# A change to a kernel

A Trainium2 kernel in Tile for eight cores. Each change is traced through the code before it is run; then its result is given, and at the end why.

## The inputs

From the reference program:

~~~python
kernel_name = 'mk_vit_tower_d1_tok_img256_r4_be659f'
~~~

The reference program's inputs, by name, type and shape, before any split over the cores:

~~~text
x: bfloat16 [16, 64, 128, 64]
L0_tok_W: bfloat16 [64, 1152]
L0_attn_Wk: bfloat16 [64, 64]
L0_attn_Wq: bfloat16 [64, 64]
L0_attn_Wv: bfloat16 [64, 64]
L0_attn_Wlr: bfloat16 [64, 1]
L0_attn_blr: bfloat16 [1]
L0_attn_Ws: bfloat16 [2, 64, 64]
L0_attn_bs: bfloat16 [2, 64]
L0_ffn_gate_w: bfloat16 [64, 16]
L0_ffn_gate_b: bfloat16 [16]
L0_ffn_w1: bfloat16 [16, 64, 128]
L0_ffn_w2: bfloat16 [16, 64, 128]
L0_ffn_w3: bfloat16 [16, 128, 64]
~~~

## The kernel

This version passes the check below.

~~~python
import math
import ml_dtypes
import numpy as np
from concourse import mybir
BF = mybir.dt.bfloat16
F16 = mybir.dt.float16
F32 = mybir.dt.float32
ACT = mybir.ActivationFunctionType
OP = mybir.AluOpType
ENG = mybir.EngineType
LR = 0.001
WD = 0.01
EPS_ADAM = 1e-8
LN_EPS = 1e-5
GSCALE = (2.0 / 64.0) * 0.1 * 0.5
NE = 16
NU = 2 * NE
NSEL = 4
def input_shard_spec():
    return {"x": (("core_a", "core_b", "hbm"), None, None, None)}
C_ID, C_CEN, C_J, C_DFT, C_TIE, C_END = 0, 128, 256, 384, 400, 416
def _consts():
    c = np.zeros((128, C_END), np.float32)
    c[:, C_ID : C_ID + 128] = np.eye(128)
    blk = np.kron(np.eye(2), np.ones((64, 64))) / 64.0
    c[:, C_CEN : C_CEN + 128] = np.eye(128) - blk
    c[:, C_J : C_J + 128] = blk
    for g in range(2):
        for f in range(9):
            for p in range(16):
                ang = 2.0 * math.pi * f * p / 16.0
                c[64 * g + f, C_DFT + p] = math.cos(ang) / 4.0
                c[64 * g + 9 + f, C_DFT + p] = -math.sin(ang) / 4.0
    c[:, C_TIE : C_TIE + 16] = -np.arange(16) * 2.0**-20
    return c.astype(np.float16)
def _sel():
    c = np.zeros((32, NSEL, 128), np.float32)
    for e in range(NSEL):
        for b in range(2):
            c[16 * b + e, e, 64 * b : 64 * b + 64] = 1.0
    return c.reshape(32, -1).astype(np.float16)
def kernel(tc, ins, outs):
    nc = tc.nc
    out = outs[0]
    x = ins["x"]
    W = ins["L0_tok_W"]
    Ws = ins["L0_attn_Ws"]
    consts_d = nc.inline_tensor(_consts(), name="consts_tab")
    sel_d = nc.inline_tensor(_sel(), name="sel_tab")
    V, S, P, T = nc.vector, nc.scalar, nc.gpsimd, nc.tensor
    H = [slice(0, 512), slice(512, 1024)]
    HALF = [slice(0, 64), slice(64, 128)]
    with (
        tc.sbuf_pool(name="const", bufs=1) as cp,
        tc.sbuf_pool(name="work", bufs=1) as wp,
        tc.sbuf_pool(name="rot", bufs=2) as rp,
        tc.manual_schedule(engines={ENG.PE, ENG.Activation, ENG.DVE, ENG.Pool}),
    ):
        def ct(shape, name, dt=BF):
            return cp.tile(shape, dt, name=name)
        wt = ct([128, 32, 64], "wt")
        cst = ct([128, C_END], "cst", F16)
        S.dma_start(out=cst[:], in_=consts_d[:, :])
        for g in range(2):
            nc.sync.dma_start(
                out=wt[64 * g : 64 * g + 18, :, :],
                in_=W[32 * g : 32 * g + 32, :].rearrange("d (r c) -> r d c", c=64),
            )
        xt = ct([128, 136, 64], "xt")
        xv = x.rearrange("b c t v -> (b c) t v")
        cuts = [0, 40, 72, 104, 128]
        for a, b in zip(cuts[:-1], cuts[1:]):
            nc.sync.dma_start(out=xt[:, a:b, :], in_=xv[:, a:b, :])
        wc = ct([128, 5, 64], "wc")
        wlr = ct([128, 1], "wlr")
        bsc = ct([128, 2], "bsc")
        blr = ct([128, 1], "blr")
        gw = ct([128, 16], "gw")
        gb = ct([128, 16], "gb")
        for b in range(2):
            S.dma_start(out=wc[HALF[b], 0, :], in_=ins["L0_attn_Wk"][:, :])
        S.preload_act_table_set("natural_log_exp_and_others")
        bdw = ct([128, 5, 128], "bdw")
        junk = ct([128, 512], "junk")
        V.memset(junk[:].bitcast(mybir.dt.uint32), 0)
        P.memset(bdw[:], 0.0)
        for b in range(2):
            P.dma_start(out=wc[HALF[b], 3:5, :], in_=Ws.rearrange("l d e -> d l e"))
        for b in range(2):
            P.dma_start(out=wlr[HALF[b], :], in_=ins["L0_attn_Wlr"][:, :])
        for b in range(2):
            P.dma_start(out=wc[HALF[b], 2, :], in_=ins["L0_attn_Wv"][:, :])
        for b in range(2):
            P.dma_start(out=wc[HALF[b], 1, :], in_=ins["L0_attn_Wq"][:, :])
        for b in range(2):
            P.dma_start(out=bsc[HALF[b], :], in_=ins["L0_attn_bs"].rearrange("l d -> d l"))
        P.dma_start(
            out=blr[:], in_=ins["L0_attn_blr"].rearrange("(a o) -> a o", a=1).to_broadcast([128, 1])
        )
        for b in range(2):
            P.dma_start(out=gw[HALF[b], :], in_=ins["L0_ffn_gate_w"][:, :])
        P.dma_start(
            out=gb[:],
            in_=ins["L0_ffn_gate_b"].rearrange("(a e) -> a e", a=1).to_broadcast([128, 16]),
        )
        w1t = ct([128, NE, 128], "w1t")
        w2t = ct([128, NE, 128], "w2t")
        w3t = ct([128, NE, 64], "w3t")
        selt = ct([32, NSEL, 128], "selt", F16)
        def late_loads():
            P.dma_start(out=selt[:], in_=sel_d[:, :].rearrange("q (e m) -> q e m", m=128))
            for t, n in ((w1t, "L0_ffn_w1"), (w2t, "L0_ffn_w2")):
                for b in range(2):
                    P.dma_start(out=t[HALF[b], :, :], in_=ins[n].rearrange("e d h -> d e h"))
            P.dma_start(out=w3t[:], in_=ins["L0_ffn_w3"].rearrange("e h o -> h e o"))
        ident = cst[:, C_ID : C_ID + 128]
        cen = cst[:, C_CEN : C_CEN + 128]
        jmat = cst[:, C_J : C_J + 128]
        epsc = ct([128, 1], "epsc", F32)
        V.memset(epsc[:], LN_EPS)
        identb = ct([128, 128], "identb")
        V.tensor_copy(out=identb[:], in_=ident)
        nj = ct([128, 128], "nj")
        V.tensor_scalar_mul(out=nj[:], in0=jmat, scalar1=-1.0)
        i2 = ct([64, 128], "i2")
        V.tensor_copy(out=i2[:, 0:64], in_=ident[0:64, 0:64])
        V.tensor_copy(out=i2[:, 64:128], in_=ident[0:64, 0:64])
        weff = ct([128, 16, 64], "weff", F16)
        WkW1 = ct([128, 128], "WkW1")
        W2T = ct([128, 128], "W2T")
        WkT = ct([128, 128], "WkT")
        h16 = wp.tile([128, 1024], F16, name="h16")
        xn = wp.tile([128, 1024], F16, name="xn")
        q16 = wp.tile([128, 1024], F16, name="q16")
        qlo = wp.tile([128, 1024], F16, name="qlo")
        xq = wp.tile([128, 1024], F16, name="xq")
        s1q = wp.tile([128, 1024], F16, name="s1q")
        s2q = wp.tile([128, 1024], F16, name="s2q")
        hhi = wp.tile([128, 1024], F16, name="hhi")
        hlo = wp.tile([128, 1024], F16, name="hlo")
        xn2 = wp.tile([128, 1024], BF, name="xn2")
        with tc.psum_pool(name="pacc", bufs=1) as pacc:
            acc = [pacc.tile([128, 512], F32, name=f"acc{n}") for n in range(2)]
            with tc.psum_pool(name="pw", bufs=1) as pw:
                wps = pw.tile([128, 2, 512], F32, name="wps", tag="wps")
                warm = pw.tile([128, 512], F32, name="warm")
                for _ in range(9):
                    T.matmul(warm[:], lhsT=junk[:, 0:128], rhs=junk[:], start=True, stop=True)
                for g in range(2):
                    for d in range(32):
                        for b in range(2):
                            T.matmul(
                                wps[HALF[b], g, 16 * d : 16 * d + 16],
                                lhsT=wt[64 * g : 64 * g + 18, d, :],
                                rhs=cst[64 * g : 64 * g + 18, C_DFT : C_DFT + 16],
                                start=True,
                                stop=True,
                                tile_position=(64 * g, 64 * b),
                            )
                for _ in range(3):
                    T.matmul(warm[:], lhsT=junk[:, 0:128], rhs=junk[:], start=True, stop=True)
                for g in range(2):
                    ps = slice(8 * g, 8 * g + 8)
                    src = wps[:].rearrange("q g (d p) -> q g d p", p=16)[:, :, :, ps]
                    dst = weff[:, ps, :].rearrange("q p (g d) -> q g d p", g=2)
                    if g == 0:
                        V.tensor_copy(out=dst, in_=src)
                    else:
                        S.activation(out=dst, in_=src, func=ACT.Copy)
                def stage1(*qs, ps=range(16)):
                    for p in ps:
                        for b in range(2):
                            for q in qs:
                                n, k = divmod(q, 2)
                                o = 1 - b if n == 1 else b
                                t0 = 32 * q + p
                                T.matmul(
                                    acc[n][HALF[o], 256 * k : 256 * k + 256],
                                    lhsT=weff[HALF[b], p, :],
                                    rhs=xt[HALF[b], t0 : t0 + 25 : 8, :],
                                    start=(p == 0 and k == 0),
                                    stop=(p == 15),
                                    tile_position=(64 * b, 64 * o),
                                    skip_group_check=True,
                                )
                stage1(0)
                for b in range(2):
                    P.tensor_copy(out=bdw[HALF[b], :, HALF[b]], in_=wc[HALF[b], :, :])
                Wk, Wq, Wv, W1, W2 = (bdw[:, i, :] for i in range(5))
                wkv = ct([128, 128], "wkv", F16)
                P.tensor_sub(out=wkv[:], in0=Wk, in1=Wv)
                wlr_rep = ct([128, 128], "wlr_rep")
                P.memset(wlr_rep[:], 0.0)
                for b in range(2):
                    P.tensor_copy(
                        out=wlr_rep[HALF[b], HALF[b]], in_=wlr[HALF[b], :].to_broadcast([64, 64])
                    )
                bcol = ct([128, 2], "bcol", F32)
                P.tensor_copy(out=bcol[:], in_=bsc[:])
                hbcol = ct([128, 2], "hbcol", F32)
                P.tensor_scalar_mul(out=hbcol[:], in0=bsc[:], scalar1=0.5)
                hblr = ct([128, 1], "hblr", F32)
                P.tensor_scalar_mul(out=hblr[:], in0=blr[:], scalar1=0.5)
                late_loads()
                nbd = ct([128, 2, 128], "nbd", F16)
                P.memset(nbd[:], 0.0)
                k_tm = wp.tile([128, 8, 2, 65], BF, name="k_tm")
                x1_tm = wp.tile([128, 8, 2, 65], BF, name="x1_tm")
                P.memset(k_tm[:, :, :, 64:65], 1.0)
                P.memset(x1_tm[:, :, :, 64:65], 1.0)
                wdec = ct([128, 2, 65], "wdec", F32)
                P.tensor_scalar_mul(out=wdec[:, :, 0:64], in0=wc[:, 3:5, :], scalar1=1.0 - LR * WD)
                P.tensor_scalar_mul(out=wdec[:, :, 64], in0=bsc[:], scalar1=1.0 - LR * WD)
                bdg = ct([128, 32], "bdg")
                P.memset(bdg[:], 0.0)
                for b in range(2):
                    P.tensor_copy(out=bdg[HALF[b], 16 * b : 16 * b + 16], in_=gw[HALF[b], :])
                gbias = ct([128, 16], "gbias", F32)
                P.tensor_add(out=gbias[:], in0=gb[:], in1=cst[:, C_TIE : C_TIE + 16])
                def spin(t, k):
                    for _ in range(k):
                        T.matmul(t[:], lhsT=junk[:, 0:128], rhs=junk[:], start=True, stop=True)
                def center(n):
                    T.matmul(
                        acc[n][:], lhsT=nj[:], rhs=h16[:, H[n]], start=False, stop=True,
                        skip_group_check=True,
                    )
                    t = rp.tile([128, 512], F16, name="sq")
                    S.activation(out=t[:], in_=acc[n][:], func=ACT.Square)
                    return t
                def rstd(pv):
                    lv = rp.tile([128, 512], F32, name="lv")
                    S.activation(out=lv[:], in_=pv[:], func=ACT.Ln, bias=epsc[:])
                    rs = rp.tile([128, 512], F32, name="rs")
                    S.activation(out=rs[:], in_=lv[:], func=ACT.Exp, scale=-0.5)
                    return rs
                stage1(1, 2)
                V.tensor_copy(
                    out=xt[:, 128:136, :], in_=xt[:, 127:128, :].to_broadcast([128, 8, 64])
                )
                S.activation(out=h16[:, H[0]], in_=acc[0][:], func=ACT.Copy)
                stage1(3, ps=range(8))
                sq0 = center(0)
                stage1(3, ps=range(8, 13))
                pv0 = pw.tile([128, 512], F32, name="pv0")
                T.matmul(pv0[:], lhsT=jmat, rhs=sq0[:], start=True, stop=True)
                rs = rstd(pv0)
                stage1(3, ps=range(13, 16))
                V.tensor_copy(out=h16[:, H[1]], in_=acc[1][:])
                V.tensor_mul(out=xn[:, H[0]], in0=acc[0][:], in1=rs[:])
                tp = pw.tile([128, 2, 128], BF, name="tp", tag="warm")
                T.transpose(tp[:, 0, :], Wk, identb)
                T.transpose(tp[:, 1, :], W2, identb)
                kk = pw.tile([128, 128], F32, name="kk")
                V.tensor_copy(out=WkT[:], in_=tp[:, 0, :])
                V.tensor_copy(out=W2T[:], in_=tp[:, 1, :])
                T.matmul(kk[:], lhsT=WkT[:], rhs=W1, start=True, stop=True)
                V.tensor_copy(out=WkW1[:], in_=kk[:])
                warm2 = pw.tile([128, 512], F32, name="warm2", tag="wps")
                sq1 = center(1)
                spin(warm2, 2)
                pv1 = pw.tile([128, 512], F32, name="pv1", tag="pv0")
                T.matmul(pv1[:], lhsT=jmat, rhs=sq1[:], start=True, stop=True)
                spin(warm2, 4)
                rs = rstd(pv1)
                S.preload_act_table_set("silu_and_others")
                V.tensor_mul(out=xn[:, H[1]], in0=acc[1][:], in1=rs[:])
            with tc.psum_pool(name="pp", bufs=6) as pp:
                def mm(name, dt=F32):
                    if dt == BF:
                        return pp.tile([128, 8, 128], BF, name=name, tag="mm")
                    return pp.tile([128, 512], F32, name=name, tag="mm")
                x1 = wp.tile([128, 1024], BF, name="x1")
                gg = wp.tile([128, 1024], BF, name="gg")
                da1 = wp.tile([128, 1024], BF, name="da1")
                da2 = wp.tile([128, 1024], BF, name="da2")
                da1_tm = wp.tile([128, 8, 128], BF, name="da1_tm")
                da2_tm = wp.tile([128, 8, 128], BF, name="da2_tm")
                def two(name):
                    return [rp.tile([128, 512], BF, name=name) for _ in range(2)]
                s1, s2, th, d1, d2 = map(two, ("s1", "s2", "th", "d1", "d2"))
                def f_a1(n):
                    t = mm("a1")
                    T.matmul(t[:], lhsT=WkW1[:], rhs=xn[:, H[n]], start=True, stop=True)
                    return t
                def fwd1(n):
                    a1 = f_a1(n)
                    pk = mm("pk")
                    T.matmul(pk[:], lhsT=Wk, rhs=xn[:, H[n]], start=True, stop=True)
                    S.activation(out=s1[n][:], in_=a1[:], func=ACT.Silu, bias=bcol[:, 0:1])
                    V.tensor_add(out=x1[:, H[n]], in0=pk[:], in1=s1[n][:])
                def alr(n):
                    pl = mm("pl")
                    T.matmul(pl[:], lhsT=wlr_rep[:], rhs=xn[:, H[n]], start=True, stop=True)
                    S.activation(out=th[n][:], in_=pl[:], func=ACT.Tanh, bias=hblr[:], scale=0.5)
                def fwd2(n):
                    a2 = mm("a2")
                    T.matmul(a2[:], lhsT=W2, rhs=x1[:, H[n]], start=True, stop=True)
                    S.activation(out=s2[n][:], in_=a2[:], func=ACT.Silu, bias=bcol[:, 1:2])
                    return a2
                def dsilu(out_, a_, l):
                    S.activation(
                        out=out_[:], in_=a_[:], func=ACT.Derivative_silu, bias=bcol[:, l : l + 1]
                    )
                def ktm(n):
                    kt = mm("kt")
                    for j in range(4):
                        T.matmul(
                            kt[:, 128 * j : 128 * j + 128],
                            lhsT=xn[:, 512 * n + 128 * j : 512 * n + 128 * j + 128],
                            rhs=Wk, start=True, stop=True,
                        )
                    o, i = (
                        k_tm[:, 4 * n : 4 * n + 4, :, 0:64],
                        kt[:].rearrange("q (j b d) -> q j b d", j=4, b=2),
                    )
                    if n == 0:
                        V.tensor_copy(out=o, in_=i)
                    else:
                        S.activation(out=o, in_=i, func=ACT.Copy)
                def pe_tr(src, n, name):
                    t = mm(name, BF)
                    for j in range(4):
                        T.transpose(
                            t[:, j, :], src[:, 512 * n + 128 * j : 512 * n + 128 * j + 128], identb
                        )
                    return t
                pes = []
                def err_a(n):
                    pe = mm("pe")
                    pes.append(pe)
                    T.matmul(pe[:], lhsT=wkv[:], rhs=xn[:, H[n]], start=True, stop=False)
                    T.matmul(pe[:], lhsT=identb, rhs=s1[n][:], start=False, stop=False)
                def err_b(n):
                    T.matmul(pes[n][:], lhsT=identb, rhs=s2[n][:], start=False, stop=True)
                    V.scalar_tensor_tensor(
                        out=gg[:, H[n]], in0=th[n][:], scalar=1.0, in1=pes[n][:],
                        op0=OP.add, op1=OP.mult,
                    )
                def x1tm(n):
                    t = pe_tr(x1, n, "xtr")
                    V.tensor_copy(
                        out=x1_tm[:, 4 * n : 4 * n + 4, :, 0:64],
                        in_=t[:, 0:4, :].rearrange("q j (b d) -> q j b d", b=2),
                    )
                def back1(n):
                    pd = mm("pd")
                    T.matmul(pd[:], lhsT=identb, rhs=gg[:, H[n]], start=True, stop=False)
                    T.matmul(pd[:], lhsT=W2T[:], rhs=da2[:, H[n]], start=False, stop=True)
                    V.tensor_mul(out=da1[:, H[n]], in0=pd[:], in1=d1[n][:])
                mine = wp.tile([64, 2, 65], BF, name="mine")
                def grad(l, xx, dd):
                    pg = mm("pg")
                    for i in range(16):
                        j, b = divmod(i, 2)
                        T.matmul(
                            pg[0:64, 0:65], lhsT=dd[:, j, HALF[b]], rhs=xx[:, j, b, :],
                            start=(i == 0), stop=(i == 15),
                        )
                    V.tensor_copy(out=mine[:, l, :], in_=pg[0:64, 0:65])
                fwd1(0)
                fwd1(1)
                alr(0)
                err_a(0)
                alr(1)
                a2_0 = fwd2(0)
                a2_1 = fwd2(1)
                S.preload_act_table_set("derivative_silu_and_others")
                err_a(1)
                err_b(0)
                err_b(1)
                dsilu(d2[0], a2_0, 1)
                dsilu(d2[1], a2_1, 1)
                x1tm(0)
                x1tm(1)
                ktm(0)
                a1 = f_a1(0)
                dsilu(d1[0], a1, 0)
                V.tensor_mul(out=da2[:, H[0]], in0=gg[:, H[0]], in1=d2[0][:])
                a1 = f_a1(1)
                dsilu(d1[1], a1, 0)
                ktm(1)
                V.tensor_mul(out=da2[:, H[1]], in0=gg[:, H[1]], in1=d2[1][:])
                back1(0)
                back1(1)
                tt = [pe_tr(da2, 0, "tda"), pe_tr(da2, 1, "tda")]
                for n in range(2):
                    S.activation(
                        out=da2_tm[:, 4 * n : 4 * n + 4, :], in_=tt[n][:, 0:4, :], func=ACT.Copy
                    )
                tt = [pe_tr(da1, 0, "tda"), pe_tr(da1, 1, "tda")]
                for n in range(2):
                    V.tensor_copy(out=da1_tm[:, 4 * n : 4 * n + 4, :], in_=tt[n][:, 0:4, :])
                grad(1, x1_tm, da2_tm)
                grad(0, k_tm, da1_tm)
                S.preload_act_table_set("silu_and_others")
                every = wp.tile([64, 8, 130], BF, name="every")
                with tc.collective(
                    replica_groups=[list(range(8))], shared_outs=[every[:]], sems=1
                ) as cc:
                    (recv,) = cc.sems
                    inc = cc.remote_dma_broadcast_einops(
                        every[:], mine[:].rearrange("p l c -> p (l c)"), remote_sem=recv,
                        repeat="R p f -> S p R f",
                    )
                    cc.wait_inc(recv, inc, acquire=[every[:]])
                pqs = []
                for n in range(2):
                    pq = mm("pq")
                    pqs.append(pq)
                    T.matmul(pq[:], lhsT=Wq, rhs=xn[:, H[n]], start=True, stop=True)
                    S.activation(out=q16[:, H[n]], in_=pq[:], func=ACT.Copy)
                    V.tensor_sub(out=qlo[:, H[n]], in0=pq[:], in1=q16[:, H[n]])
                def spinm(k):
                    t = mm("warm")
                    spin(t, k)
                spinm(2)
                nb = wp.tile([128, 2], F32, name="nb")
                for l in range(2):
                    pgs = mm("pgs")
                    for r in range(8):
                        for b in range(2):
                            T.matmul(
                                pgs[HALF[b], 0:64],
                                lhsT=every[:, r, 65 * l : 65 * l + 64],
                                rhs=identb[0:64, 0:64],
                                start=(r == 0), stop=(r == 7),
                            )
                    for r in range(8):
                        T.matmul(
                            pgs[:, 64:65], lhsT=i2[:], rhs=every[:, r, 65 * l + 64 : 65 * l + 65],
                            start=(r == 0), stop=(r == 7),
                        )
                    gab = rp.tile([128, 65], F32, name="gab")
                    S.activation(out=gab[:], in_=pgs[:, 0:65], func=ACT.Abs)
                    V.tensor_scalar_add(out=gab[:], in0=gab[:], scalar1=EPS_ADAM / GSCALE)
                    V.reciprocal(out=gab[:], in_=gab[:])
                    gs = rp.tile([128, 65], F32, name="gs")
                    V.tensor_mul(out=gs[:], in0=pgs[:, 0:65], in1=gab[:])
                    for b in range(2):
                        s_ = HALF[b]
                        V.scalar_tensor_tensor(
                            out=nbd[s_, l, s_], in0=gs[s_, 0:64], scalar=-LR,
                            in1=wdec[s_, l, 0:64], op0=OP.mult, op1=OP.add,
                        )
                    V.scalar_tensor_tensor(
                        out=nb[:, l : l + 1], in0=gs[:, 64:65], scalar=-LR,
                        in1=wdec[:, l, 64:65], op0=OP.mult, op1=OP.add,
                    )
                def r1(n):
                    a1 = mm("qa1")
                    T.matmul(a1[:], lhsT=nbd[:, 0, :], rhs=q16[:, H[n]], start=True, stop=True)
                    S.activation(out=s1q[:, H[n]], in_=a1[:], func=ACT.Silu, bias=nb[:, 0:1])
                    V.tensor_add(out=xq[:, H[n]], in0=q16[:, H[n]], in1=s1q[:, H[n]])
                def r2(n):
                    a2 = mm("qa2")
                    T.matmul(a2[:], lhsT=nbd[:, 1, :], rhs=xq[:, H[n]], start=True, stop=True)
                    S.activation(out=s2q[:, H[n]], in_=a2[:], func=ACT.Silu, bias=nb[:, 1:2])
                for t in (q16, qlo):
                    for n in range(2):
                        T.matmul(
                            acc[n][:], lhsT=cen, rhs=t[:, H[n]], start=False, stop=True,
                            skip_group_check=True,
                        )
                r1(0)
                r1(1)
                spinm(2)
                r2(0)
                r2(1)
                for t in (s1q, s2q):
                    for n in range(2):
                        T.matmul(
                            acc[n][:], lhsT=cen, rhs=t[:, H[n]], start=False, stop=True,
                            skip_group_check=True,
                        )
                S.preload_act_table_set("natural_log_exp_and_others")
                sqs = []
                for n in range(2):
                    sq2 = rp.tile([128, 512], F16, name="sq")
                    sqs.append(sq2)
                    S.activation(out=sq2[:], in_=acc[n][:], func=ACT.Square)
                for n in range(2):
                    V.tensor_copy(out=hhi[:, H[n]], in_=acc[n][:])
                    V.tensor_sub(out=hlo[:, H[n]], in0=acc[n][:], in1=hhi[:, H[n]])
            with tc.psum_pool(name="pm", bufs=3) as pm:
                def pair(name):
                    return pm.tile([128, 2, 512], F32, name=name, tag="pair")
                got = cp.tile([128, 2, 8, 512], BF, name="got")
                dispb = [cp.tile([128, NE, 512], BF, name=f"dispb{n}") for n in range(2)]
                sls, xss, hids = {}, {}, {}
                def m_sel(e):
                    db = pacc.tile([128, 512], F32, name="db", tag="acc1")
                    T.matmul(db[:], lhsT=selt[:, e, :], rhs=dT[:, H[0]], start=True, stop=True)
                    xs = rp.tile([128, 512], BF, name="xs", bufs=6)
                    V.tensor_mul(out=xs[:], in0=xn2[:, H[0]], in1=db[:])
                    xss[e] = xs
                def m_h1(u):
                    c, e = divmod(u, NE)
                    t = pair("h1")
                    for b in range(2):
                        T.matmul(
                            t[:, b, :], lhsT=w1t[HALF[b], e, :], rhs=xn2[HALF[b], H[c]],
                            start=True, stop=True,
                        )
                    sl = rp.tile([128, 2, 512], BF, name="sl", bufs=6)
                    S.activation(out=sl[:], in_=t[:], func=ACT.Silu)
                    sls[u] = sl
                def m_xs(u):
                    c, e = divmod(u, NE)
                    xs = rp.tile([128, 512], BF, name="xs", bufs=6)
                    P.tensor_mul(out=xs[:], in0=xn2[:, H[c]], in1=dispb[c][:, e, :])
                    xss[u] = xs
                def m_h2(u):
                    c, e = divmod(u, NE)
                    t = pair("h2")
                    for b in range(2):
                        T.matmul(
                            t[:, b, :], lhsT=w2t[HALF[b], e, :], rhs=xss[u][HALF[b], :],
                            start=True, stop=True,
                        )
                    hid = rp.tile([128, 2, 512], BF, name="hid", bufs=6)
                    V.tensor_mul(out=hid[:], in0=t[:], in1=sls[u][:])
                    hids[u] = hid
                def m_w3(u):
                    c, e = divmod(u, NE)
                    for b in range(2):
                        T.matmul(
                            y[c][HALF[b], :], lhsT=w3t[:, e, :], rhs=hids[u][:, b, :],
                            start=False, stop=(e == NE - 1), skip_group_check=True,
                        )
                def m_res(c):
                    for i, t in enumerate((h16, q16, s1q, s2q)):
                        T.matmul(
                            y[c][:], lhsT=ident, rhs=t[:, H[c]], start=(i == 0), stop=False,
                            skip_group_check=True,
                        )
                def finish(c):
                    yb = rp.tile([128, 512], BF, name="yb")
                    S.activation(
                        out=yb[:].rearrange("q (j jj v) -> q jj j v", j=4, jj=2),
                        in_=y[c][:].rearrange("q (jj j v) -> q jj j v", jj=2, j=4), func=ACT.Copy,
                    )
                    pz = pacc.tile([128, 4, 128], BF, name=f"pz{c}", tag=f"acc{c}")
                    for j in range(4):
                        T.transpose(pz[:, j, :], yb[:, 128 * j : 128 * j + 128], identb)
                    yt = wp.tile([128, 2, 4, 64], BF, name=f"yt{c}")
                    pzv = pz[:].rearrange("q j (b d) -> q b j d", b=2)
                    if c == 0:
                        V.tensor_copy(out=yt[:], in_=pzv)
                    else:
                        for b in range(2):
                            V.tensor_copy(out=yt[:, b], in_=pzv[:, 1 - b])
                    with tc.collective(
                        replica_groups=[list(range(8))], shared_outs=[got[:, c, :, :]], sems=1
                    ) as cc:
                        (recv,) = cc.sems
                        inc = cc.remote_dma_broadcast_einops(
                            got[:, c, :, :], yt[:].rearrange("q b j d -> q (b j d)"),
                            remote_sem=recv, repeat="R p f -> S p R f",
                        )
                        cc.wait_inc(recv, inc, acquire=[got[:, c, :, :]])
                    ov = out.rearrange("rb (v h jj j) d -> h jj v rb (j d)", v=64, h=2, jj=2)
                    for jj in range(2):
                        nc.sync.dma_start(
                            out=ov[c, jj],
                            in_=got[HALF[jj], c, :, :].rearrange("v r (b f) -> v (r b) f", b=2),
                        )
                pv = pair("pv")
                lg = pair("lg")
                wrm = pair("wrm")
                def junkmm(t, k):
                    for _ in range(k):
                        T.matmul(t, lhsT=junk[:, 0:128], rhs=junk[:], start=True, stop=True)
                for n in range(2):
                    for j in range(4):
                        k = 4 * n + j
                        T.matmul(
                            lg[:, 1, 2 * k : 2 * k + 2],
                            lhsT=sqs[n][:, 128 * j : 128 * j + 128],
                            rhs=cst[:, C_J : C_J + 128 : 64], start=True, stop=True,
                        )
                    T.matmul(pv[:, n, :], lhsT=jmat, rhs=sqs[n][:], start=True, stop=True)
                for n in range(2):
                    for k in range(4 * n, 4 * n + 4):
                        for i, t in enumerate((hhi, hlo)):
                            T.matmul(
                                wrm[:, n, 32 * k : 32 * k + 32],
                                lhsT=t[:, 128 * k : 128 * k + 128],
                                rhs=bdg[:], start=(i == 0), stop=(i == 1),
                            )
                def gt(name, k, dt=F32):
                    return [wp.tile([128, 8, k], dt, name=f"{name}{n}") for n in range(2)]
                L, top, z, ez = gt("L", 16), gt("top", 8), gt("z", 17), gt("ez", 18, BF)
                msk, rd, disp = gt("msk", 16, BF), gt("rd", 1), gt("disp", 16, BF)
                lt = wp.tile([128, 16], F32, name="lt")
                rt = wp.tile([128, 16], F32, name="rt")
                S.activation(out=lt[:], in_=lg[:, 1, 0:16], func=ACT.Ln, bias=epsc[:])
                S.activation(out=rt[:], in_=lt[:], func=ACT.Exp, scale=-0.5)
                lv2 = wp.tile([128, 2, 512], F32, name="lv2")
                rs2 = wp.tile([128, 2, 512], F32, name="rs2")
                S.activation(out=lv2[:], in_=pv[:], func=ACT.Ln, bias=epsc[:])
                S.activation(out=rs2[:], in_=lv2[:], func=ACT.Exp, scale=-0.5)
                bc = lambda t: t.to_broadcast([128, 8, 16])
                def g_top(n):
                    V.tensor_tensor(
                        out=L[n][:],
                        in0=wrm[:, n, 128 * n : 128 * n + 128].rearrange("q (g e) -> q g e", e=16),
                        in1=bc(rt[:, 8 * n : 8 * n + 8].unsqueeze(2)), op=OP.mult,
                    )
                    V.tensor_tensor(
                        out=L[n][:], in0=L[n][:], in1=bc(gbias[:].unsqueeze(1)), op=OP.add
                    )
                    for g in range(8):
                        V.max(out=top[n][:, g, :], in_=L[n][:, g, :])
                    V.tensor_tensor(
                        out=z[n][:, :, 0:16], in0=L[n][:], in1=bc(top[n][:, :, 0:1]),
                        op=OP.subtract,
                    )
                    V.tensor_sub(out=z[n][:, :, 16], in0=top[n][:, :, 1], in1=top[n][:, :, 0])
                    S.activation(out=ez[n][:, :, 0:17], in_=z[n][:], func=ACT.Exp)
                    V.tensor_tensor(
                        out=msk[n][:], in0=L[n][:], in1=bc(top[n][:, :, 1:2]), op=OP.is_ge
                    )
                def g_disp(n):
                    V.tensor_scalar_add(out=rd[n][:], in0=ez[n][:, :, 16:17], scalar1=1.0)
                    V.reciprocal(out=rd[n][:], in_=rd[n][:])
                    V.tensor_mul(out=msk[n][:], in0=msk[n][:], in1=ez[n][:, :, 0:16])
                    V.tensor_mul(out=disp[n][:], in0=msk[n][:], in1=bc(rd[n][:]))
                pdt = pair("pdt")[:, 0, :].bitcast(BF).rearrange("q (k t) -> q k t", k=8)
                dT = wp.tile([32, 1024], BF, name="dT")
                dT_d = nc.dram_tensor("dT_scratch", [32, 1024], BF)
                def g_tr(n):
                    for k in range(4):
                        T.transpose(
                            pdt[0:32, 4 * n + k, :],
                            disp[n][:, 2 * k : 2 * k + 2, :].rearrange("q b e -> q (b e)"), identb,
                        )
                def g_dma(n):
                    V.tensor_copy(
                        out=dT[:, H[n]],
                        in_=pdt[0:32, 4 * n : 4 * n + 4, :].rearrange("q k t -> q (k t)"),
                    )
                    nc.sync.dma_start(out=dT_d[:, H[n]], in_=dT[:, H[n]])
                    cut = [NSEL, 8, 12, 16] if n == 0 else [0, 4, 8, 12, 16]
                    for e0, e1 in zip(cut[:-1], cut[1:]):
                        for b in range(2):
                            nc.sync.dma_start(
                                out=dispb[n][HALF[b], e0:e1, :],
                                in_=dT_d[16 * b + e0 : 16 * b + e1, H[n]]
                                .unsqueeze(0)
                                .to_broadcast([64, e1 - e0, 512]),
                            )
                def g_xn(n):
                    V.tensor_mul(out=xn2[:, H[n]], in0=acc[n][:], in1=rs2[:, n, :])
                junkmm(lg[:, 0, :], 10)
                g_top(0)
                g_top(1)
                S.preload_act_table_set("silu_and_others")
                g_disp(0)
                g_tr(0)
                g_xn(0)
                m_h1(0)
                junkmm(lg[:, 0, :], 2)
                m_h1(1)
                g_dma(0)
                g_xn(1)
                g_disp(1)
                y = [pacc.tile([128, 512], F32, name="y0", tag="acc0"), None]
                m_sel(0)
                m_res(0)
                g_tr(1)
                g_dma(1)
                m_sel(1)
                m_h2(0)
                m_sel(2)
                for u in range(NU):
                    if NSEL <= u + 4 < NU:
                        m_xs(u + 4)
                    if u + 2 < NU:
                        m_h1(u + 2)
                    if u + 1 < NU:
                        m_h2(u + 1)
                    if u + 3 < NSEL:
                        m_sel(u + 3)
                    if u == NE:
                        y[1] = pacc.tile([128, 512], F32, name="y1", tag="acc1")
                        m_res(1)
                    if u >= 2:
                        m_w3(u - 2)
                    if u - 2 == NE - 1:
                        finish(0)
                m_w3(NU - 2)
                m_w3(NU - 1)
                finish(1)
~~~

## The check

Each version is built for the chip and then run in the instruction-level simulator with its race detector on. The run must end, and the outputs must be finite and agree with the reference within bounds. A version can fail by a data race, a semaphore race, a deadlock, NaN or inf, wrong values, a read of memory that it has not written, or a refusal by the build. The simulator fills memory that was never written with NaN and refuses most reads of bytes that still belong to an earlier tile. Tile gives a tile its slot at its first write; tiles of one tag take their slots in the order in which the code first writes them, while other ready work may be reordered; a deadlock over slots is found when the kernel is built. The race detector takes semaphore waits and drains, with what follows from them, as order. Queue order serves between TensorE's matmuls and transposes, except in the row-tile case below; on another engine it does not order a compute instruction's write after an earlier compute instruction's read, whatever the distance. It also counts as data races, when nothing orders them, two engines on one PSUM bank and 32-partition quadrant, reads included; two matmuls from different row tiles of one tiling mode into one bank and quadrant; and two Pool instructions in which different Q7 cores both read or both write the same 16 partitions, the cores being counted from each operand's start partition. A wait on an engine's compute instruction covers its earlier compute instructions. Most reads of SBUF or PSUM bytes last written under another tensor's name are refused, padding included.

## Change 1, to the kernel above

~~~diff
--- before.py
+++ after.py
@@ -142,7 +142,7 @@
         with tc.psum_pool(name="pacc", bufs=1) as pacc:
             acc = [pacc.tile([128, 512], F32, name=f"acc{n}") for n in range(2)]
             with tc.psum_pool(name="pw", bufs=1) as pw:
-                wps = pw.tile([128, 2, 512], F32, name="wps", tag="wps")
+                wps = [pw.tile([128, 512], F32, name=f"wps{g}") for g in range(2)]
                 warm = pw.tile([128, 512], F32, name="warm")
                 for _ in range(9):
                     T.matmul(warm[:], lhsT=junk[:, 0:128], rhs=junk[:], start=True, stop=True)
@@ -150,7 +150,7 @@
                     for d in range(32):
                         for b in range(2):
                             T.matmul(
-                                wps[HALF[b], g, 16 * d : 16 * d + 16],
+                                wps[g][HALF[b], 16 * d : 16 * d + 16],
                                 lhsT=wt[64 * g : 64 * g + 18, d, :],
                                 rhs=cst[64 * g : 64 * g + 18, C_DFT : C_DFT + 16],
                                 start=True,
@@ -160,9 +160,8 @@
                 for _ in range(3):
                     T.matmul(warm[:], lhsT=junk[:, 0:128], rhs=junk[:], start=True, stop=True)
                 for g in range(2):
-                    ps = slice(8 * g, 8 * g + 8)
-                    src = wps[:].rearrange("q g (d p) -> q g d p", p=16)[:, :, :, ps]
-                    dst = weff[:, ps, :].rearrange("q p (g d) -> q g d p", g=2)
+                    src = wps[g][:].rearrange("q (d p) -> q d p", p=16)
+                    dst = weff[:, :, 32 * g : 32 * g + 32].rearrange("q p d -> q d p")
                     if g == 0:
                         V.tensor_copy(out=dst, in_=src)
                     else:
@@ -239,7 +238,15 @@
                     out=xt[:, 128:136, :], in_=xt[:, 127:128, :].to_broadcast([128, 8, 64])
                 )
                 S.activation(out=h16[:, H[0]], in_=acc[0][:], func=ACT.Copy)
+                tp = pw.tile([128, 2, 128], BF, name="tp", tag="wps1")
+                T.transpose(tp[:, 0, :], Wk, identb)
+                T.transpose(tp[:, 1, :], W2, identb)
+                kk = pw.tile([128, 128], F32, name="kk")
+                V.tensor_copy(out=WkT[:], in_=tp[:, 0, :])
+                V.tensor_copy(out=W2T[:], in_=tp[:, 1, :])
                 stage1(3, ps=range(8))
+                T.matmul(kk[:], lhsT=WkT[:], rhs=W1, start=True, stop=True)
+                V.tensor_copy(out=WkW1[:], in_=kk[:])
                 sq0 = center(0)
                 stage1(3, ps=range(8, 13))
                 pv0 = pw.tile([128, 512], F32, name="pv0")
@@ -248,15 +255,7 @@
                 stage1(3, ps=range(13, 16))
                 V.tensor_copy(out=h16[:, H[1]], in_=acc[1][:])
                 V.tensor_mul(out=xn[:, H[0]], in0=acc[0][:], in1=rs[:])
-                tp = pw.tile([128, 2, 128], BF, name="tp", tag="warm")
-                T.transpose(tp[:, 0, :], Wk, identb)
-                T.transpose(tp[:, 1, :], W2, identb)
-                kk = pw.tile([128, 128], F32, name="kk")
-                V.tensor_copy(out=WkT[:], in_=tp[:, 0, :])
-                V.tensor_copy(out=W2T[:], in_=tp[:, 1, :])
-                T.matmul(kk[:], lhsT=WkT[:], rhs=W1, start=True, stop=True)
-                V.tensor_copy(out=WkW1[:], in_=kk[:])
-                warm2 = pw.tile([128, 512], F32, name="warm2", tag="wps")
+                warm2 = pw.tile([128, 512], F32, name="warm2", tag="wps0")
                 sq1 = center(1)
                 spin(warm2, 2)
                 pv1 = pw.tile([128, 512], F32, name="pv1", tag="pv0")
@@ -310,14 +309,10 @@
                             lhsT=xn[:, 512 * n + 128 * j : 512 * n + 128 * j + 128],
                             rhs=Wk, start=True, stop=True,
                         )
-                    o, i = (
-                        k_tm[:, 4 * n : 4 * n + 4, :, 0:64],
-                        kt[:].rearrange("q (j b d) -> q j b d", j=4, b=2),
-                    )
-                    if n == 0:
-                        V.tensor_copy(out=o, in_=i)
-                    else:
-                        S.activation(out=o, in_=i, func=ACT.Copy)
+                    V.tensor_copy(
+                        out=k_tm[:, 4 * n : 4 * n + 4, :, 0:64],
+                        in_=kt[:].rearrange("q (j b d) -> q j b d", j=4, b=2),
+                    )
                 def pe_tr(src, n, name):
                     t = mm(name, BF)
                     for j in range(4):
@@ -364,33 +359,37 @@
                 err_a(0)
                 alr(1)
                 a2_0 = fwd2(0)
+                ktm(0)
                 a2_1 = fwd2(1)
                 S.preload_act_table_set("derivative_silu_and_others")
+                ktm(1)
                 err_a(1)
                 err_b(0)
                 err_b(1)
                 dsilu(d2[0], a2_0, 1)
                 dsilu(d2[1], a2_1, 1)
                 x1tm(0)
-                x1tm(1)
-                ktm(0)
                 a1 = f_a1(0)
                 dsilu(d1[0], a1, 0)
                 V.tensor_mul(out=da2[:, H[0]], in0=gg[:, H[0]], in1=d2[0][:])
                 a1 = f_a1(1)
                 dsilu(d1[1], a1, 0)
-                ktm(1)
+                x1tm(1)
                 V.tensor_mul(out=da2[:, H[1]], in0=gg[:, H[1]], in1=d2[1][:])
+                def da2tm(n):
+                    t = pe_tr(da2, n, "tda")
+                    S.activation(
+                        out=da2_tm[:, 4 * n : 4 * n + 4, :], in_=t[:, 0:4, :], func=ACT.Copy
+                    )
+                def da1tm(n):
+                    t = pe_tr(da1, n, "tda")
+                    V.tensor_copy(out=da1_tm[:, 4 * n : 4 * n + 4, :], in_=t[:, 0:4, :])
                 back1(0)
+                da2tm(0)
                 back1(1)
-                tt = [pe_tr(da2, 0, "tda"), pe_tr(da2, 1, "tda")]
-                for n in range(2):
-                    S.activation(
-                        out=da2_tm[:, 4 * n : 4 * n + 4, :], in_=tt[n][:, 0:4, :], func=ACT.Copy
-                    )
-                tt = [pe_tr(da1, 0, "tda"), pe_tr(da1, 1, "tda")]
-                for n in range(2):
-                    V.tensor_copy(out=da1_tm[:, 4 * n : 4 * n + 4, :], in_=tt[n][:, 0:4, :])
+                da2tm(1)
+                da1tm(0)
+                da1tm(1)
                 grad(1, x1_tm, da2_tm)
                 grad(0, k_tm, da1_tm)
                 S.preload_act_table_set("silu_and_others")
@@ -479,20 +478,22 @@
                     sq2 = rp.tile([128, 512], F16, name="sq")
                     sqs.append(sq2)
                     S.activation(out=sq2[:], in_=acc[n][:], func=ACT.Square)
-                for n in range(2):
-                    V.tensor_copy(out=hhi[:, H[n]], in_=acc[n][:])
-                    V.tensor_sub(out=hlo[:, H[n]], in0=acc[n][:], in1=hhi[:, H[n]])
+                    V.tensor_copy(out=hhi[:, H[1 - n]], in_=acc[1 - n][:])
+                V.tensor_sub(out=hlo[:, H[0]], in0=acc[0][:], in1=hhi[:, H[0]])
             with tc.psum_pool(name="pm", bufs=3) as pm:
                 def pair(name):
                     return pm.tile([128, 2, 512], F32, name=name, tag="pair")
                 got = cp.tile([128, 2, 8, 512], BF, name="got")
                 dispb = [cp.tile([128, NE, 512], BF, name=f"dispb{n}") for n in range(2)]
                 sls, xss, hids = {}, {}, {}
+                dbs = {}
                 def m_sel(e):
-                    db = pacc.tile([128, 512], F32, name="db", tag="acc1")
-                    T.matmul(db[:], lhsT=selt[:, e, :], rhs=dT[:, H[0]], start=True, stop=True)
+                    if e % 2 == 0:
+                        dbs[0] = pair("db")
+                    db = dbs[0][:, e % 2, :]
+                    T.matmul(db, lhsT=selt[:, e, :], rhs=dT[:, H[0]], start=True, stop=True)
                     xs = rp.tile([128, 512], BF, name="xs", bufs=6)
-                    V.tensor_mul(out=xs[:], in0=xn2[:, H[0]], in1=db[:])
+                    V.tensor_mul(out=xs[:], in0=xn2[:, H[0]], in1=db)
                     xss[e] = xs
                 def m_h1(u):
                     c, e = divmod(u, NE)
@@ -580,7 +581,7 @@
                             rhs=cst[:, C_J : C_J + 128 : 64], start=True, stop=True,
                         )
                     T.matmul(pv[:, n, :], lhsT=jmat, rhs=sqs[n][:], start=True, stop=True)
-                for n in range(2):
+                def g_log(n):
                     for k in range(4 * n, 4 * n + 4):
                         for i, t in enumerate((hhi, hlo)):
                             T.matmul(
@@ -588,10 +589,15 @@
                                 lhsT=t[:, 128 * k : 128 * k + 128],
                                 rhs=bdg[:], start=(i == 0), stop=(i == 1),
                             )
+                g_log(0)
                 def gt(name, k, dt=F32):
                     return [wp.tile([128, 8, k], dt, name=f"{name}{n}") for n in range(2)]
-                L, top, z, ez = gt("L", 16), gt("top", 8), gt("z", 17), gt("ez", 18, BF)
-                msk, rd, disp = gt("msk", 16, BF), gt("rd", 1), gt("disp", 16, BF)
+                L, top, msk, disp = gt("L", 16), gt("top", 8), gt("msk", 16, BF), gt("disp", 16, BF)
+                z = wp.tile([128, 8, 17], F32, name="z")
+                ez = wp.tile([128, 8, 18], BF, name="ez")
+                rd = wp.tile([128, 8, 1], F32, name="rd")
+                dm, th2, w2nd = (wp.tile([128, 8, 1], F32, name=k) for k in ("dm", "th2", "w2nd"))
+                msk1 = wp.tile([128, 8, 16], BF, name="mtop")
                 lt = wp.tile([128, 16], F32, name="lt")
                 rt = wp.tile([128, 16], F32, name="rt")
                 S.activation(out=lt[:], in_=lg[:, 1, 0:16], func=ACT.Ln, bias=epsc[:])
@@ -612,33 +618,51 @@
                     )
                     for g in range(8):
                         V.max(out=top[n][:, g, :], in_=L[n][:, g, :])
+                def g_exp0():
                     V.tensor_tensor(
-                        out=z[n][:, :, 0:16], in0=L[n][:], in1=bc(top[n][:, :, 0:1]),
-                        op=OP.subtract,
-                    )
-                    V.tensor_sub(out=z[n][:, :, 16], in0=top[n][:, :, 1], in1=top[n][:, :, 0])
-                    S.activation(out=ez[n][:, :, 0:17], in_=z[n][:], func=ACT.Exp)
+                        out=z[:, :, 0:16], in0=L[0][:], in1=bc(top[0][:, :, 0:1]), op=OP.subtract
+                    )
+                    V.tensor_sub(out=z[:, :, 16], in0=top[0][:, :, 1], in1=top[0][:, :, 0])
+                    S.activation(out=ez[:, :, 0:17], in_=z[:], func=ACT.Exp)
                     V.tensor_tensor(
-                        out=msk[n][:], in0=L[n][:], in1=bc(top[n][:, :, 1:2]), op=OP.is_ge
-                    )
-                def g_disp(n):
-                    V.tensor_scalar_add(out=rd[n][:], in0=ez[n][:, :, 16:17], scalar1=1.0)
-                    V.reciprocal(out=rd[n][:], in_=rd[n][:])
-                    V.tensor_mul(out=msk[n][:], in0=msk[n][:], in1=ez[n][:, :, 0:16])
-                    V.tensor_mul(out=disp[n][:], in0=msk[n][:], in1=bc(rd[n][:]))
-                pdt = pair("pdt")[:, 0, :].bitcast(BF).rearrange("q (k t) -> q k t", k=8)
+                        out=msk[0][:], in0=L[0][:], in1=bc(top[0][:, :, 1:2]), op=OP.is_ge
+                    )
+                def g_disp0():
+                    V.tensor_scalar_add(out=rd[:], in0=ez[:, :, 16:17], scalar1=1.0)
+                    V.reciprocal(out=rd[:], in_=rd[:])
+                    V.tensor_mul(out=msk[0][:], in0=msk[0][:], in1=ez[:, :, 0:16])
+                    V.tensor_mul(out=disp[0][:], in0=msk[0][:], in1=bc(rd[:]))
+                def g_tanh1():
+                    V.tensor_sub(out=dm[:], in0=top[1][:, :, 0:1], in1=top[1][:, :, 1:2])
+                    S.activation(out=th2[:], in_=dm[:], func=ACT.Tanh, scale=0.5)
+                    V.tensor_tensor(
+                        out=msk[1][:], in0=L[1][:], in1=bc(top[1][:, :, 1:2]), op=OP.is_ge
+                    )
+                    V.tensor_tensor(
+                        out=msk1[:], in0=L[1][:], in1=bc(top[1][:, :, 0:1]), op=OP.is_ge
+                    )
+                def g_disp1():
+                    V.tensor_scalar(
+                        out=w2nd[:], in0=th2[:], scalar1=-0.5, scalar2=0.5, op0=OP.mult, op1=OP.add
+                    )
+                    V.tensor_mul(out=msk[1][:], in0=msk[1][:], in1=bc(w2nd[:]))
+                    V.tensor_mul(out=msk1[:], in0=msk1[:], in1=bc(th2[:]))
+                    V.tensor_add(out=disp[1][:], in0=msk[1][:], in1=msk1[:])
+                def pdt_view(t):
+                    return t.bitcast(BF).rearrange("q (k t) -> q k t", k=8)
+                pdt = [pdt_view(pair("pdt")[:, 0, :]), None]
                 dT = wp.tile([32, 1024], BF, name="dT")
                 dT_d = nc.dram_tensor("dT_scratch", [32, 1024], BF)
                 def g_tr(n):
                     for k in range(4):
                         T.transpose(
-                            pdt[0:32, 4 * n + k, :],
+                            pdt[n][0:32, k, :],
                             disp[n][:, 2 * k : 2 * k + 2, :].rearrange("q b e -> q (b e)"), identb,
                         )
                 def g_dma(n):
                     V.tensor_copy(
                         out=dT[:, H[n]],
-                        in_=pdt[0:32, 4 * n : 4 * n + 4, :].rearrange("q k t -> q (k t)"),
+                        in_=pdt[n][0:32, 0:4, :].rearrange("q k t -> q (k t)"),
                     )
                     nc.sync.dma_start(out=dT_d[:, H[n]], in_=dT[:, H[n]])
                     cut = [NSEL, 8, 12, 16] if n == 0 else [0, 4, 8, 12, 16]
@@ -652,36 +676,45 @@
                             )
                 def g_xn(n):
                     V.tensor_mul(out=xn2[:, H[n]], in0=acc[n][:], in1=rs2[:, n, :])
-                junkmm(lg[:, 0, :], 10)
                 g_top(0)
-                g_top(1)
+                g_exp0()
                 S.preload_act_table_set("silu_and_others")
-                g_disp(0)
+                V.tensor_sub(out=hlo[:, H[1]], in0=acc[1][:], in1=hhi[:, H[1]])
+                g_disp0()
+                junkmm(lg[:, 0, :], 5)
                 g_tr(0)
                 g_xn(0)
                 m_h1(0)
-                junkmm(lg[:, 0, :], 2)
+                g_dma(0)
+                g_log(1)
                 m_h1(1)
-                g_dma(0)
-                g_xn(1)
-                g_disp(1)
-                y = [pacc.tile([128, 512], F32, name="y0", tag="acc0"), None]
+                g_top(1)
                 m_sel(0)
-                m_res(0)
-                g_tr(1)
-                g_dma(1)
                 m_sel(1)
                 m_h2(0)
+                y = [pacc.tile([128, 512], F32, name="y0", tag="acc0"), None]
+                m_res(0)
+                m_h1(2)
                 m_sel(2)
+                m_sel(3)
+                m_h2(1)
+                g_tanh1()
                 for u in range(NU):
                     if NSEL <= u + 4 < NU:
                         m_xs(u + 4)
-                    if u + 2 < NU:
+                    if 3 <= u + 2 < NU:
                         m_h1(u + 2)
-                    if u + 1 < NU:
+                    if 2 <= u + 1 < NU:
                         m_h2(u + 1)
-                    if u + 3 < NSEL:
-                        m_sel(u + 3)
+                    if u == 1:
+                        g_xn(1)
+                        g_disp1()
+                        pdt[1] = pdt_view(
+                            pacc.tile([128, 512], F32, name="pdt1", tag="acc1")[:]
+                        )
+                        g_tr(1)
+                    if u == 2:
+                        g_dma(1)
                     if u == NE:
                         y[1] = pacc.tile([128, 512], F32, name="y1", tag="acc1")
                         m_res(1)
~~~

### Trace

1. The hunks in order.
 - `wps` is split into `wps0` and `wps1`, one bank each. The weff copies are divided by g, not by p.
 - `tp` and `kk` move before `stage1(3, ps=range(8))`. `tp` takes tag `wps1` and `warm2` takes `wps0`.
 - Both `ktm` copies go to Vector. `ktm`, `x1tm` and the da1/da2 transposes are reordered in pool `pp` (6 banks).
 - The `hhi` copies swap halves, and `hlo[:, H[1]]` is deferred.
 - `db` becomes a `pair` holding two experts.
 - `g_log(1)` is deferred. Half 1 is gated through Tanh with new tiles `dm`, `th2`, `w2nd`, `msk1`.
 - `pdt[1]` moves to tag `acc1`. `g_xn(1)`, `g_disp1`, `g_tr(1)` and `g_dma(1)` move into the unit loop at u=1 and u=2.

2. PSUM totals. Pool `pw` had wps (2), warm, kk and pv0. It now has wps0, wps1, warm, kk and pv0: five banks, plus two in pacc. `pm` stays at 3×2 plus 2, exactly 8. `tp` is 2×128×2 = 512 bytes, within one bank.

3. weff indexing. `src` is `wps[g]` as (q, d, p) with 32×16. `dst` is `weff[:, :, 32g:32g+32]` permuted to (q, d, p). The old form put (g, d) at column 32g+d, so the values land in the same place. For g=0, d=0, p=15 goes to `weff[:,15,0]`; for g=1, d=31 goes to column 63. All 16×64 elements are written. Vector reads bank wps0 and Scalar reads wps1, so the engines do not share a bank. Row tile 64g writes only `wps[g]`, so the two row tiles stay in different banks.

4. `tp` on `wps1`: could a transpose land while Scalar still reads wps1? `tp` gets its slot at its first write, after wps1's accessors have released it. That Scalar copy depends only on earlier matmuls, and `stage1` already needs weff. `Wk` and `W2` are Pool copies into `bdw`, written earlier in the code. `kk` reads `WkT`, copied before it. The interposed matmuls touch neither acc bank, so the open accumulations keep their bits. `warm2` on `wps0` likewise follows a finished Vector read.

5. Slots in `pp`. First writes: a1, pk, a1, pk, pl0, pe0, pl1, a2_0, kt0, a2_1, kt1, pe1. If slots went round strictly, pe1 (twelfth) would fall on pe0 (sixth), which stays live until `err_b(0)`, later on TensorE. Is that a deadlock? The original `pm` code settles it: `lg` was still written by `junkmm(lg[:, 0, :], 2)` after h1(0), while `pdt` was already open. Either strict order, by call or by first write, would have blocked `pdt` or h1(0) on lg. So a free slot is taken. At pe1 only pe0, a2_0 and a2_1 must remain; the rest are released by Vector or Scalar reads that precede in the code. At least one slot frees up.

6. Later `pp` order. Scalar releases a2_0 and a2_1 in the two `dsilu(d2...)`. `da2tm(0)` reads da2 H[0], written before `back1(0)`. `da1tm(n)` follows both `back1` calls. `x1tm(1)` precedes the da2 H[1] multiply and `grad(1, ...)`. The `k_tm` ones column is still set by Pool. No read precedes its writer.

7. hhi/hlo. n=0: Scalar reads acc0, Vector acc1. n=1: Scalar acc1, Vector acc0. Tile orders the cross-engine bank meetings. `hlo` H[1] is written after `g_exp0`, and `g_log(1)` reads it later. `g_log(0)` uses k=0..3, only H[0]. `g_log(1)` fills `wrm[:,1,128:256]`, exactly what `g_top(1)` reads. Bank 0 of wrm is untouched by it.

8. Slots in `pm`: lg, pv, wrm, pdt0, h1(0), h1(1), db, h2(0), h1(2), db, h2(1).
 - `pdt0` and h1(0) use lg and pv; `junkmm(...,5)` on lg precedes `g_tr(0)`.
 - h1(1) uses pdt0 (freed by the `g_dma(0)` copy) or h1(0) (freed by Silu). Even if it had to take wrm, `g_top(1)` depends on `g_log(1)`, which precedes it on TensorE.
 - The first db needs one of wrm, h1(1), h1(0) or pdt0, freed by earlier Vector or Scalar work.
 - The second db comes after the two `m_sel` multiplies. h2(1) waits on readers of earlier tiles only.
 No wait points forward, so there is no cycle.

9. Loop bounds by hand. Before the loop: h1(0..2), sel(0..3), h2(0..1). u=0: xs(4) only. u=1: xs(5), h1(3), h2(2). u=2: xs(6), h1(4), h2(3), w3(0). u=12: xs(16). u=14: h1(16). u=31: w3(29), then 30 and 31 afterwards. Each unit occurs once. xs(6) is the seventh tile over 6 buffers and takes xs(0), read by h2(0). hid has at most four live.

10. Tag `acc1`: `g_xn(1)`, the last reader of acc[1], comes before the `pdt1` transposes at u=1. At u=2 Vector copies `pdt[1][0:32, 0:4, :]`, precisely the 32×512 elements written. y1 opens at u=16, after that read. xn2 H[1] (u=1) precedes h1(16), and dispb[1] (u=2) precedes xs(16). y0 opens after every acc0 reader, `g_xn(0)` last.

11. Gate arithmetic. With d = top1−top2 and th = tanh(d/2), `w2nd` = 0.5−0.5·th = sigmoid(−d). The top expert gets w2nd+th = 0.5+0.5·th, and the second gets w2nd. That equals the old exp(z)/(1+exp(−d)), within bf16 rounding. Is Tanh's table active? `silu_and_others` is preloaded before, and `alr` runs Tanh under the same set. All operands are SBUF tiles with 8×16 broadcasts, legal for Vector; `dm` and `th2` are fully written.

12. Engine and bank sharing for `db`: e%2 selects a separate bank of the pair, and Vector reads the half that its matmul wrote. The Trainium skill's PSUM page says any two engines on one bank and quadrant collide; Tile serializes a same-bank pair of engines within a tensor.

13. Weighing: no failing step was met. The riskiest new access is pdt1's transposes into acc1's bank, closed by `g_xn(1)` preceding the tile and the release on it. The remaining doubt is slot order in `pp`, answered in step 5. The forecast is a pass.

Verdict before the run: it passes the check (chance of passing: 88 in 100).

### Result

The version passed the check.

## Why change 1 passed

A near version deadlocked:

~~~text
concourse.bass_interp.DeadlockException: Deadlock detected!
Tile msk1_844 (needed by I-958, InstTensorTensor from kernel.py::641) is waiting for a slot of tag 'msk1' (without tag= or offset=, a tile's tag is its name) of pool 'work' (bufs=1); all of that tag's slots are held by msk1_835.
Tile xs_1035 (needed by I-1036, InstTensorTensor from kernel.py::512) is waiting for a slot of tag 'xs' (without tag= or offset=, a tile's tag is its name) of pool 'rot' (bufs=6); all of that tag's slots are held by xs_1007, xs_1021, xs_948, xs_959, xs_961, xs_983.
If the tiles on a line above must be live at the same time, raise bufs= for their tag or give some of them another tag.
[cut]
~~~

From that version to this one:

~~~diff
--- before.py
+++ after.py
@@ -598,5 +598,5 @@
                 rd = wp.tile([128, 8, 1], F32, name="rd")
                 dm, th2, w2nd = (wp.tile([128, 8, 1], F32, name=k) for k in ("dm", "th2", "w2nd"))
-                msk1 = wp.tile([128, 8, 16], BF, name="msk1")
+                msk1 = wp.tile([128, 8, 16], BF, name="mtop")
                 lt = wp.tile([128, 16], F32, name="lt")
                 rt = wp.tile([128, 16], F32, name="rt")
~~~

The easiest place to break was the name of the new mask tile. `gt("msk", 16, BF)` names its tiles `f"{name}{n}"`, so `msk[1]` already holds the name `msk1` in pool `work` (bufs=1). The passing version gives the second-half top-expert mask `name="mtop"`, hence its own tag and slot.

The near version wrote `name="msk1"` there. The rule comes from its message: "without tag= or offset=, a tile's tag is its name". Tile msk1_844 waits on tag 'msk1', held by msk1_835, which is the `gt` tile, the only other tile of that name in the pool.

`g_tanh1` first writes `msk[1]`, then the new mask with `is_ge` against `top[1][:, :, 0:1]`. The slot frees only after the last reader of `msk[1]`, the add `out=disp[1][:], in0=msk[1][:], in1=msk1[:]` in `g_disp1`. That add needs both masks, so the two must be live together, and the wait closes on itself. The xs_1035 wait is likely a knock-on; the message does not link the two.

The kernel before the change had only the `gt` tile under `msk1`. The deadlock arises in the build, so no program would reach a chip; the passing version on a chip is not run.

The trace in hindsight. The forecast was right. Step 1 is loose on `kk`: only its `tile()` call moves before `stage1(3, ps=range(8))`, while its matmul and the copy to `WkW1` stand after that call. The pass rested on steps 5, 8 and 10, which close the PSUM slots and the `acc1` reuse, and on steps 9 and 11 for loop bounds and gate values.

None of them asked what tag each new `work` tile takes: step 11 checks that operands are legal and step 13 names `pdt1` as riskiest, while `mtop` beside `msk1` goes unmentioned. That was the nearest fault.

Step 5's inference that a free slot is taken rather than a strict rotation rests on `lg` in the passing code. Step 11 takes Tanh's table from `alr` running under the same set. The pass settles the slot doubt of step 13.

To carry over. When a change adds tiles without tag=, offset= or bufs= to a bufs=1 pool, expand every generated name, such as `f"{name}{n}"`, and check that no two tiles live together share one, since such a tile's tag is its name.
